# A change to a kernel

A Trainium2 kernel in raw Bass. Each change is traced through the code before it is run; then its result is given, and at the end why.

## The inputs

From the reference program:

~~~python
kernel_name = 'mk_cond_resid_d2_seqx_r2_b4e9fa'
~~~

The reference program's inputs, by name, type and shape:

~~~text
x: float32 [8, 512, 512]
cond_256: float32 [8, 128]
mask_SxS_bk1: bool [512, 512]
L0_cond_Wq: float32 [512, 512]
L0_cond_Wk: float32 [512, 512]
L0_cond_Wv: float32 [512, 512]
L0_cond_Wo: float32 [512, 512]
L0_cond_rms_scale: float32 [512]
L0_cond_Wc: float32 [1024, 128]
L0_cond_bc: float32 [1024]
L1_cond_q_right: float32 [4, 128]
L1_cond_spectral_gate: float32 [1, 1, 1, 128]
~~~

## The kernel

This version passes the check below. Parts that the changes do not touch are left out, as marked.

~~~python
from contextlib import ExitStack
import concourse.bass as bass
from concourse import mybir
ALU = mybir.AluOpType
ACT = mybir.ActivationFunctionType
AX_X = mybir.AxisListType.X
F32 = mybir.dt.float32
F32R = mybir.dt.float32r
BF16 = mybir.dt.bfloat16
U8 = mybir.dt.uint8
P = 128
B, S, E = 8, 512, 512
H, D = 16, 32
C = 128
KC = E // P
TC = S // P
HG = P // D
NG = H // HG
U = B * NG
TILES = TC * HG
N = U * TILES
RING, SLOTS = 12, HG + 1
EARLY = ((4, range(0, 3)), (5, range(3, 6)), (6, range(6, 9)))
EARLY_END = 9
SCORE_AHEAD, MASK_AHEAD, EXP_AHEAD = 7, 5, 2
SCORE_BANKS, TURN_BANKS = 3, 3
ALL, PARTS = tuple(range(TC)), ((0, 1), (2,), (3,))
GROUPS = [(u, ALL) for u in range(U - 2)] + [(u, part) for part in PARTS for u in (U - 2, U - 1)]
V = len(GROUPS)
ORDER = [(v, u, i, c) for v, (u, chunks) in enumerate(GROUPS) for i in range(HG) for c in chunks]
SIZE = [HG * len(chunks) for _, chunks in GROUPS]
FIRST = [sum(SIZE[:v]) for v in range(V + 1)]
KIND = ["early"] * NG + ["whole"] * (U - 2 - NG) + ["half"] * 2 + ["part"] * 4
GROUP_OF = {(u, c): v for v, (u, chunks) in enumerate(GROUPS) for c in chunks}
VALUES_AT = {'early': 1, 'whole': 1, 'half': 1, 'part': 1}
INVERT_AT = {'early': 0, 'whole': 0, 'half': 0, 'part': 0}
SPREAD_AT = {'half': 1, 'part': 1}
SCALE_OUT_AT = {'early': 1, 'whole': 1, 'half': 2, 'part': 1}
NORM_AT = {'early': 3, 'whole': 3, 'half': 4, 'part': 2}
HI_AT = {'half': 6, 'part': 3}
LO_AT = {'half': 6, 'part': 3}
MASKS = {'early': (2, 1, 1, 0, 0, 3, 1, 1, 1, 0, 2, 1, 1, 1, 1, 0), 'whole': (2, 1, 1, 0, 0, 3, 1, 1, 1, 0, 2, 1, 1, 1, 1, 0), 'half': (0, 1, 2, 2, 1, 1, 1, 0), 'part': (1, 1, 1, 1)}
EXPS = {'early': (0, 5, 2, 0, 0, 0, 2, 0, 2, 1, 0, 0, 3, 1, 0, 0), 'whole': (0, 5, 2, 0, 0, 0, 2, 0, 2, 1, 0, 0, 3, 1, 0, 0), 'half': (0, 2, 1, 1, 1, 2, 0, 1), 'part': (0, 2, 1, 1)}
BY_ACT = {'early': '0101010101010101', 'whole': '0101010101010101', 'half': '01010011', 'part': '0101'}
BY_ACT = "".join(BY_ACT[kind] for kind in KIND)
HELD_AT = {c: [(c, at) for at in (3, 4, 4, 6, 6, 8, 9, 10, 10, 12, 13, 14)] for c in range(TC)}
HELD_OUT = {(c + 1, 1): c for c in range(TC)}
CHUNKS, LATE = TC * B - 2, (TC * B - 2, TC * B - 1)
POOL_GROUPS, LATE_X = U - 3, TC * (B - 1)
PROJECT_AT = {m: [(m + NG, at) for at in (3, 4, 4, 6, 6, 8, 9, 10, 10, 12, 13, 14)] for m in range(LATE_X - 2)}
PROJECT_AT[LATE_X - 2] = [(U - 2, at) for at in (3, 3, 4, 4, 4, 4, 5, 5, 5, 6, 6, 7)]
PROJECT_AT[LATE_X - 1] = [(U - 1, at) for at in (3, 3, 4, 4, 4, 4, 5, 5, 6, 6, 6, 7)]
PROJECT_AT[LATE_X] = [(U, at) for at in (2, 2, 2, 2, 3, 3, 3, 3, 4, 4, 4, 4)]
PROJECT_AT[LATE_X + 1] = [(U + 1, at) for at in (3, 3, 3, 3, 3, 4, 4, 4, 4, 4, 5, 5)]
PROJECT_AT[LATE_X + 2] = [(U + 2, at) for at in (3, 3, 3, 3, 3, 3, 4, 4, 4, 6, 6, 6)]
LATE_SHIFTS = {U - 2: (LATE_X - 2,), U - 1: (LATE_X - 1, LATE_X), U: (LATE_X + 1,), U + 1: (LATE_X + 2,), U + 2: (LATE_X + 3,), U + 3: ()}
SQUARE = {(m + NG + 1, 0): m for m in range(LATE_X)} | {(U + 1, 1): LATE_X, (U + 2, 2): LATE_X + 1}
RESCALE = {(m + NG + 1, 1): m for m in range(LATE_X)} | {(U + 1, 2): LATE_X, (U + 2, 3): LATE_X + 1}
RESIDUAL = {(m + NG + 1, 1 if m < LATE_X - 2 else 3): m for m in range(LATE_X)} | {(U + 1, 3): LATE_X, (U + 3, 0): LATE_X + 1}
WARM = 10
MASKED = 1e30
QSCALE = -float(D) ** -0.5
RMS_EPS, NORM_EPS = 1e-6, 1e-8
def f32(ap):
    return ap.bitcast(F32)
class Rows:
    def __init__(self, nc, ctx, scr):
        self.q = ctx.enter_context(nc.sbuf_tensor("q_rows", [P, 2, HG, S], F32R))
        self.k = ctx.enter_context(nc.sbuf_tensor("k_rows", [P, 2, HG, S], F32R))
        self.q_in = [ctx.enter_context(nc.semaphore(f"q_in{i}")) for i in range(2)]
        self.k_in = [ctx.enter_context(nc.semaphore(f"k_in{i}")) for i in range(2)]
        self.last_k_in = ctx.enter_context(nc.semaphore("last_k_in"))
        self.scr = scr
    def load_q(self, sp, u, r):
        sp.dma_start(f32(self.q[r * D:(r + 1) * D, u % 2]),
                     self.scr["q"][u, r % 2].rearrange("(i d) t -> d i t", d=D)).then_inc(self.q_in[u % 2], 16)
    def load_k(self, sp, u, r):
        sp.dma_start(f32(self.k_of(u)[r * D:(r + 1) * D]),
                     self.scr["k"][u, r // 2].rearrange("(i d) t -> d i t", d=D)).then_inc(
                         self.last_k_in if u == U - 1 else self.k_in[u % 2], 16)
    def k_of(self, u):
        return self.last_k if u == U - 1 else self.k[:, u % 2]
class Scores:
    def __init__(self, nc, ctx, rows, mask_bias, probs, score_ps):
        self.rows, self.mask_bias, self.probs, self.ps = rows, mask_bias, probs, score_ps
        self.den = ctx.enter_context(nc.sbuf_tensor("den", [P, 2, HG, TC], F32))
        self.least = ctx.enter_context(nc.sbuf_tensor("least", [P, 32], F32))
        self.scored, self.masked, self.exped, self.turned, self.inverted, self.spread, self.passed = [
            ctx.enter_context(nc.semaphore(n))
            for n in ("scored", "masked", "exped", "turned", "inverted", "spread", "passed")]
    def score(self, pe, n):
        v, u, i, c = ORDER[n]
        if n == FIRST[v]:
            pe.wait_ge(self.rows.q_in[u % 2], 64 * (u // 2 + 1))
            if u == U - 1:
                pe.wait_ge(self.rows.last_k_in, 64)
            else:
                pe.wait_ge(self.rows.k_in[u % 2], 64 * (u // 2 + 1))
        if n >= SCORE_BANKS:
            pe.wait_ge(self.masked, n - SCORE_BANKS + 1)
        pe.matmul(self.ps[:, n % SCORE_BANKS, :], self.rows.q[:, u % 2, i, c * P:(c + 1) * P], self.rows.k_of(u)[:, i, :],
                  start=True, stop=True).then_inc(self.scored, 1)
    def mask(self, dve, n):
        v, u, i, c = ORDER[n]
        dve.wait_ge(self.scored, n + 1)
        if n >= RING:
            dve.wait_ge(self.turned, n - RING + 1)
        dve.sem_inc(self.passed, 1)
        dve.tensor_tensor_reduce(self.probs[:, n % RING, :], self.ps[:, n % SCORE_BANKS, :], self.mask_bias[:, c, :], 1.0,
                                 3e38, ALU.add, ALU.min, self.least[:, n % 32:n % 32 + 1]).then_inc(self.masked, 1)
    def exp(self, act, n):
        v, u, i, c = ORDER[n]
        act.wait_ge(self.masked, n + 1)
        if n == FIRST[v] and v >= 2:
            act.wait_ge(self.inverted, v - 1)
        act.activation(self.probs[:, n % RING, :], self.probs[:, n % RING, :], ACT.Exp,
                       bias=self.least[:, n % 32:n % 32 + 1], scale=-1.0,
                       accum_out=self.den[:, v % 2, i, c:c + 1]).then_inc(self.exped, 1)
class Kept:
    def __init__(self, nc, ctx):
        def sb(name, shape, dt):
            return ctx.enter_context(nc.sbuf_tensor(name, shape, dt))
        self.o_hi = sb("o_hi", [P, 2, NG, S], F32R)
        self.o_lo = sb("o_lo", [P, 2, NG, S], F32R)
        self.values = sb("v_sb", [P, 2, TC, E], F32R)
        self.mod = sb("mod_b", [P, 2, 2 * E], F32)
        self.v_in = [ctx.enter_context(nc.semaphore(f"v_in{i}")) for i in range(2)]
        self.x_hi, self.x_lo = self.o_hi, self.o_lo
        self.w_hi_q, self.w_hi_v = self.values[:, 0], self.values[:, 1]
        self.w_lo_v = self.mod[:, :, :].rearrange("p b (k e) -> p (b k) e", e=E).bitcast(F32R)
def projections(nc, held, block, banks, xT, wT, scr, raw, setup, rows, scores, late, kept, done, wo_hi, wo_lo, mask,
                condT, cond, wcT, bc, rms_scale, q_right, gate, mod_scr, mask_bias, rot, ident):
    with ExitStack() as ctx:
        def sb(name, shape, dt):
            return ctx.enter_context(nc.sbuf_tensor(name, shape, dt))
        def sem(name):
            return held.enter_context(nc.semaphore(name))
# ... lines 138 to 187 left out
        VT, QKT = TC, 2 * NG
        TASKS = VT + QKT
        W_ORDER = (2, 0, 1, 3)
        LOADED = 16 * 8
        @block.sync
        def _(sp):
            def load_x(b, p):
                sp.dma_start(x_raw[p], xT[b].rearrange("(k p) t -> p k t", p=P)).then_inc(x_in[p], 16)
            def load_w(n):
                sp.dma_start(w_raw[n % 2], wT[W_ORDER[n]].rearrange("(k p) e -> p k e", p=P)).then_inc(w_in[n % 2], 16)
# ... lines 198 to 216 left out
            def store_v(b, c):
                sp.wait_ge(v_copied, VT * b + c + 1)
                sp.dma_start(scr["v"][b, c], v_out[:, c, :]).then_inc(v_stored[c], 16)
            def store_qk(b, which, g):
                sp.wait_ge(qk_lo_ready, QKT * b + NG * which + g + 1)
                to = scr["qk"[which]][b * NG + g]
                sp.dma_start(to[0], late[:, g, :]).then_inc(qk_stored[g], 16)
                sp.dma_start(to[1], late[:, 4 + g, :]).then_inc(qk_stored[g], 16)
# ... lines 225 to 258 left out
        def _(act):
            def split_w(n):
                act.wait_ge(w_in[n % 2], 16)
                act.activation(w_hi[W_ORDER[n]][:, :, :], w_raw[n % 2], ACT.Copy).then_inc(w_hi_ready, 1)
            def split_x(b, p):
                act.wait_ge(x_in[p], 8 * (b + p))
                if not (isinstance(b, int) and b < 2):
                    act.wait_ge(projected, TASKS * (b - 1))
                act.activation(x_hi[:, p], x_raw[p], ACT.Copy).then_inc(x_hi_ready, 1)
            def batch(b, p, more, first=False, last=False):
                tiles_of_v = 0 if last else VT
                for c in range(tiles_of_v):
                    act.wait_ge(projected, TASKS * b + c + 1)
                    if not first:
                        act.wait_ge(v_stored[c], 16 * b)
                    act.activation(v_out[:, c, :], proj[:, c, :], ACT.Copy).then_inc(v_copied, 1)
                if first:
                    split_w(2)
                for m in range(QKT):
                    act.wait_ge(projected, TASKS * b + tiles_of_v + m + 1)
                    if not (first and m < 4):
                        act.wait_ge(qk_stored[m % 4], 64 * b + 32 * (m // 4))
                    act.activation(qk_hi[m % 4], proj[:, m % 4, :], ACT.Copy,
                                   scale=QSCALE if m < NG else 1.0).then_inc(qk_hi_ready, 1)
                    if first and m == NG - 1:
                        act.wait_ge(loaded, LOADED)
                        act.activation(c_sig[:, :], cT[:, :], ACT.Exp, scale=-1.0).then_inc(sig_exp, 1)
                    if m == (NG if first else 1) and more:
                        split_x(b + 1, 1 - p)
                    for after, tiles in EARLY:
                        for n in tiles if last and m == after + 1 else ():
                            scores.exp(act, n)
            act.dma_start(x_raw[0][:, 0], xT[0, 0:P, :]).then_inc(first_x_in[0], 16)
            for k in range(KC):
                act.wait_ge(first_w_in[k], 16)
                act.activation(w_hi[2][:, k], w_raw[0][:, k], ACT.Copy).then_inc(first_hi, 1)
                act.wait_ge(first_x_in[k], 16)
                act.activation(x_hi[:, 0, k], x_raw[0][:, k], ACT.Copy).then_inc(first_hi, 1)
            for k in range(KC):
                act.wait_ge(second_w_in[k], 16)
                act.activation(w_hi[0][:, k], w_raw[1][:, k], ACT.Copy).then_inc(second_hi, 1)
            batch(0, 0, True, first=True)
            with act.Fori(1, B - 2, 2) as b:
                batch(b, 1, True)
                batch(b + 1, 0, True)
            batch(B - 1, 1, False, last=True)
        @block.vector
        def _(dve):
            def split_w(n):
                dve.wait_ge(w_hi_ready, n - 1)
                dve.tensor_tensor(w_lo[W_ORDER[n]][:, :, :], w_raw[n % 2], f32(w_hi[W_ORDER[n]][:, :, :]),
                                  ALU.subtract).then_inc(w_lo_ready, 1)
            def split_x(b, p):
                dve.wait_ge(x_hi_ready, b)
                dve.tensor_tensor(x_lo[:, p], x_raw[p], f32(x_hi[:, p]), ALU.subtract).then_inc(x_lo_ready, 1)
            done = [0]
            def link(ins):
                done[0] += 1
                ins.then_inc(dve_step, 1)
                dve.wait_ge(dve_step, done[0])
            def mask_and_gate():
# ... lines 320 to 325 left out
                link(dve.tensor_scalar(row_nan[:, :], row_nan[:, :], 0.0, None, ALU.mult))
                dve.tensor_reduce(nan_part[:, :], row_nan[:, :], AX_X, ALU.add).then_inc(nan_ready, 1)
                dve.wait_ge(sig_exp, 1)
                link(dve.tensor_scalar(c_sig[:, :], c_sig[:, :], 1.0, None, ALU.add))
# ... lines 330 to 364 left out
            link(dve.tensor_tensor(mod[:, E:], mod_ps[0:B, 1, :], bc8[:, E:], ALU.add))
            dve.scalar_tensor_tensor(mod[:, E:], mod[:, E:], 1.0, rms8[:, :], ALU.add, ALU.mult).then_inc(mod_ready, 1)
            batch(B - 2, 0, True)
            batch(B - 1, 1, False, last=True)
        @block.tensor
        def _(pe):
            def warm():
                pe.wait_ge(warm_set, 1)
                for _ in range(WARM):
                    last = pe.matmul(banks[:, 7, :], mask_bias[:, 0, 0:P], mask_bias[:, 0, :], start=True, stop=True)
                last.then_inc(warmed, 1)
# ... lines 376 to 392 left out
            def passes(out, hi, lo, other_hi, other_lo, second=False):
                for k in range(KC):
                    if second:
                        pe.wait_ge(second_lo, k + 1)
                    pe.matmul(out, hi(k), other_hi(k), start=(k == 0), stop=False)
                    pe.matmul(out, hi(k), other_lo(k), start=False, stop=False)
                    last = pe.matmul(out, lo(k), other_hi(k), start=False, stop=(k == KC - 1))
                last.then_inc(projected, 1)
# ... lines 401 to 441 left out
        def _(pool):
            done = [0]
            def link(ins):
                done[0] += 1
                ins.then_inc(pool_step, 1)
                pool.wait_ge(pool_step, done[0])
            pool.memset(ones8[:, :], 1.0).then_inc(nan_ready, 1)
            pool.memset(neg_half[:, :], -0.5)
            link(pool.memset(ident[:, :], 0.0))
            link(pool.affine_select(out=ident[:, :], in_=ident[:, :], compare_op=ALU.not_equal, fill=1.0,
                                    base=0, pattern=[[-1, P]], channel_multiplier=1))
            pool.wait_ge(loaded, LOADED)
            link(pool.tensor_tensor(square[:, :, :], quat[:, :, :], quat[:, :, :], ALU.mult))
            link(pool.tensor_tensor(square[:, 0:4, :], square[:, 0:4, :], square[:, 4:8, :], ALU.add))
            pool.tensor_tensor(square[:, 4:6, :], square[:, 0:2, :], square[:, 2:4, :], ALU.add)
            link(pool.tensor_tensor(square[:, 6:8, :], square[:, 8:10, :], square[:, 10:12, :], ALU.add))
            sums = square[:, 4:8, :].rearrange("p (q h) d -> p q h d", h=2)
            link(pool.tensor_tensor(square[:, 0:2, :], sums[:, :, 0, :], sums[:, :, 1, :], ALU.add))
            link(pool.tensor_scalar(square[:, 0:2, :], square[:, 0:2, :], 1.0, NORM_EPS, ALU.mult, ALU.add))
            link(pool.tensor_tensor(square[:, 2:4, :], square[:, 0:2, :],
                                    neg_half[:, :].unsqueeze(2).to_broadcast([P, 2, C]), ALU.pow))
            pool.tensor_tensor(quat[:, 0:4, :], quat[:, 0:4, :],
                               square[:, 2, :].unsqueeze(1).to_broadcast([P, 4, C]), ALU.mult)
            link(pool.tensor_tensor(square[:, 8, :], square[:, 3, :], gate_b[:, :], ALU.mult))
            link(pool.tensor_tensor(quat[:, 8:12, :], quat[:, 8:12, :],
                                    square[:, 8, :].unsqueeze(1).to_broadcast([P, 4, C]), ALU.mult))
            by_left = [[(0, 1), (1, -1), (2, -1), (3, -1)], [(1, 1), (0, 1), (3, -1), (2, 1)],
                       [(2, 1), (3, 1), (0, 1), (1, -1)], [(3, 1), (2, -1), (1, 1), (0, 1)]]
            by_right = [[(0, 1), (1, 1), (2, 1), (3, 1)], [(1, -1), (0, 1), (3, -1), (2, 1)],
                        [(2, -1), (3, 1), (0, 1), (1, -1)], [(3, -1), (2, -1), (1, 1), (0, 1)]]
            pool.wait_ge(w_in[1], 16)
            link(pool.tensor_copy(w_hi[3][:, :, :], w_raw[1]))
            link(pool.tensor_tensor(w_lo[3][:, :, :], w_raw[1], f32(w_hi[3][:, :, :]), ALU.subtract))
            pool.wait_ge(w_lo_ready, 1)
            for i in range(4):
                for k in range(4):
                    q, sign = by_left[i][k]
                    pool.tensor_scalar(left[:, k, i, :], quat[:, q, :], float(sign), 0.0, ALU.mult, ALU.add)
            for k in range(4):
                for j in range(4):
                    q, sign = by_right[k][j]
                    last = pool.tensor_scalar(right[:, k, j, :], quat[:, 8 + q, :], float(sign), 0.0, ALU.mult, ALU.add)
            link(last)
            for k in range(4):
                to = rot if k == 0 else term
                for j in range(4):
                    last = pool.tensor_tensor(to[:, j], left[:, k], right[:, k, j, :].unsqueeze(1).to_broadcast([P, 4, C]),
                                              ALU.mult)
                link(last)
                if k > 0:
                    link(pool.tensor_tensor(rot[:, :, :, :], rot[:, :, :, :], term[:, :, :, :], ALU.add))
            for i in range(4):
                last = pool.tensor_scalar(rot[:, i, i, :], rot[:, i, i, :], 1.0, 1.0, ALU.mult, ALU.add)
            last.then_inc(rot_ready, 1)
def attention(nc, held, block, banks, x, scr, rows, scores, late, late_x, kept, done, mod_scr, out, rot, ident, wo_hi,
              wo_lo):
    with ExitStack() as ctx:
        def sb(name, shape, dt=F32):
            return ctx.enter_context(nc.sbuf_tensor(name, shape, dt))
        def sem(name):
            return held.enter_context(nc.semaphore(name))
        probs, den = scores.probs, scores.den
        scored, masked, exped, turned = scores.scored, scores.masked, scores.exped, scores.turned
# ... lines 505 to 508 left out
        turned_probs = sb("turned_probs", [P, SLOTS, TC, S])
# ... lines 510 to 523 left out
        mix = late[:, 0:4, :]
        acc = late[:, 6:8, :]
        turn_ps, value_ps, y_ps = [banks[:, j, :] for j in (0, 1, 4)], banks[:, 2, :], banks[:, 3, :]
        late_ps = banks[:, 5:8, :]
# ... lines 528 to 534 left out
        valued, normed = sem("valued"), sem("normed")
# ... lines 536 to 543 left out
        mixing = sem("mixing")
        paired = sem("paired")
        rotated = sem("rotated")
        PLACES = []
# ... lines 548 to 552 left out
        PLACE = {what: at for at, what in enumerate(PLACES)}
        def by_act(n):
            return BY_ACT[n] == "1"
        def outs(eng, n):
            return BY_ACT[:n + 1].count("1" if eng == "act" else "0")
        def turn_bank(what, n):
            return turn_ps[PLACE[what, n] % TURN_BANKS]
        def bank_free(pe, what, n):
            at = PLACE[what, n] - TURN_BANKS
            kind, n = PLACES[at] if at >= 0 else (None, 0)
            if kind == "scale":
                pe.wait_ge(scale_out, n + 1)
            elif kind == "tile" and by_act(n):
                pe.wait_ge(out_act, outs("act", n))
            elif kind == "tile":
                pe.wait_ge(out_dve, outs("dve", n))
        def span(chunks):
            return slice(chunks[0] * P, (chunks[-1] + 1) * P)
        def take_waits(eng):
            eng.sem_inc(passed, 1)
        def rotation_products(eng, to, chunk):
            return eng.tensor_tensor(to.rearrange("p j (i d) -> p j i d", i=4), rot[:, :, :, :],
                                     chunk.rearrange("p (j d) -> p j d", j=4).unsqueeze(2).to_broadcast([P, 4, 4, C]),
                                     ALU.mult)
        rows.last_k = values_and_k[:, 0]
        late_mix = [probs[:, 4 * j:4 * j + 4, :] for j in range(2)]
        late_out = [turned_probs[:, 3, j, :] for j in range(2)]
        late_in = [sem(f"late_in{c}") for c in range(TC)]
        late_stored = [sem(f"late_stored{j}") for j in range(2)]
        late_squared, late_scaled, late_rstd_ready = sem("late_squared"), sem("late_scaled"), sem("late_rstd_ready")
        late_mean, late_summed, late_mixed = sem("late_mean"), sem("late_summed"), sem("late_mixed")
        late_paired, late_added, late_rotated = sem("late_paired"), sem("late_added"), sem("late_rotated")
        def x_of(m):
            return late_x[:, m % TC] if m >= LATE_X else x_s[:, m % 2]
        def y_of(m):
            return y_ps if m < CHUNKS else late_ps[:, m - CHUNKS, :]
        @block.sync
        def _(sp):
            def load_unit(u):
                if u >= 2:
                    sp.wait_ge(scored, TILES * (u - 1))
                for r in range(4):
                    rows.load_q(sp, u, r)
                    if u < U - 1:
                        rows.load_k(sp, u, r)
            def load_v(b):
                if b >= 2:
                    sp.wait_ge(valued, NG * (b - 1))
                if b == B - 1:
                    sp.wait_ge(held_stored, 16 * TC)
                sp.dma_start(v_sb[:, b % 2], scr["v"][b].rearrange("c p e -> p c e")).then_inc(v_in[b % 2], 16)
            def load_mod(b):
                if b >= 2:
                    sp.wait_ge(summed, TC * (b - 1))
                sp.dma_start(mod[:, b % 2], mod_scr[b].partition_broadcast(P)).then_inc(mod_in[b % 2], 16)
            def load_x(b, c):
                if TC * b + c >= 2:
                    sp.wait_ge(rotated, TC * b + c - 1)
                sp.dma_start(x_s[:, c % 2], x[b, c * P:(c + 1) * P, :]).then_inc(x_in[c % 2], 16)
            def store(m):
                b, c = m // TC, m % TC
                sp.wait_ge(rotated, m + 1)
                sp.dma_start(out[b, c * P:(c + 1) * P, :], acc[:, c % 2]).then_inc(stored[c % 2], 16)
            def store_held(c):
                sp.wait_ge(held_copied, c + 1)
                sp.dma_start(scr["v"][B - 1, c], scaled[:, :]).then_inc(held_stored, 16)
# ... lines 619 to 621 left out
            for v, (u, chunks) in enumerate(GROUPS):
# ... lines 623 to 627 left out
                if 1 <= v <= NG:
                    store_held(v - 1)
                if NG <= v < NG + LATE_X:
                    load_x(v // NG - 1, v % NG)
                if v >= NG + 2:
                    store(v - NG - 2)
                if u + 2 < U:
                    load_unit(u + 2)
                if v == U - 4:
                    sp.wait_ge(valued, NG * (B - 1))
                    for r in range(4):
                        rows.load_k(sp, U - 1, r)
# ... lines 640 to 643 left out
                if v == U - 3:
                    for c in range(TC):
                        sp.dma_start(late_x[:, c], x[B - 1, c * P:(c + 1) * P, :]).then_inc(late_in[c], 16)
            for m in range(V - NG - 2, CHUNKS):
                store(m)
            for j, m in enumerate(LATE):
                sp.wait_ge(late_rotated, j + 1)
                sp.dma_start(out[m // TC, m % TC * P:(m % TC + 1) * P, :], late_out[j]).then_inc(late_stored[j], 16)
            for j in range(2):
                sp.wait_ge(stored[j], 16 * len(range(j, CHUNKS, 2)))
            for j in range(2):
                sp.wait_ge(late_stored[j], 16)
        @block.tensor
        def _(pe):
            def turn(n):
                pe.wait_ge(exped, n + 1)
                if n < 2:
                    pe.wait_ge(qk_lo_ready, 2 * NG * B - 2 + n)
                bank_free(pe, "tile", n)
                for j in range(TC):
                    last = pe.transpose(turn_bank("tile", n)[:, j * P:(j + 1) * P], probs[:, n % RING, j * P:(j + 1) * P],
                                        ident[:, :])
                last.then_inc(turned, 1)
            def turn_scale(v):
                pe.wait_ge(spread, v + 1)
                bank_free(pe, "scale", v)
                for c in GROUPS[v][1]:
                    last = pe.transpose(turn_bank("scale", v)[:, c * P:(c + 1) * P],
                                        inv_d[:, c].rearrange("p i d -> p (i d)"), ident[:, :])
                last.then_inc(scale_turned, 1)
            def values(v, part):
                u, chunks = GROUPS[v]
                b, g, cols = u // NG, u % NG, span(chunks)
                if part == 0 and v % NG == 0:
                    pe.wait_ge(v_in[b % 2], 16 * (b // 2 + 1))
                if part == 0:
                    if v == 0:
                        pe.wait_ge(qk_lo_ready, 2 * NG * B)
                    pe.wait_ge(out_act, outs("act", FIRST[v + 1] - 1))
                    pe.wait_ge(out_dve, outs("dve", FIRST[v + 1] - 1))
                    if v > 0:
                        pe.wait_ge(normed if v <= POOL_GROUPS else o_ready, v)
                for i in range(HG):
                    h = HG * g + i
                    last = pe.matmul(value_ps[i * D:(i + 1) * D, cols], v_sb[:, b % 2, part, h * D:(h + 1) * D],
                                     turned_probs[:, (HG * u + i) % SLOTS, part, cols],
                                     start=(part == 0), stop=(part == TC - 1))
                if part == TC - 1:
                    last.then_inc(valued, 1)
            def held_values(c, part):
                k, way = part // 3, part % 3
# ... lines 695 to 704 left out
            def project(m, part):
                b, c = m // TC, m % TC
                k, way = part // 3, part % 3
                if way == 0:
                    pe.wait_ge(o_ready, GROUP_OF[NG * b + k, c] + 1)
                if part == 0 and m == 0:
                    pe.wait_ge(held_copied, TC)
                if part == 0 and 0 < m < CHUNKS:
                    pe.wait_ge(scaled_ready, m)
                if part == 0 and m >= CHUNKS:
                    pe.wait_ge(masked, N)
                t = slice(c * P, (c + 1) * P)
                left = o_lo if way == 2 else o_hi
                right = wo_lo if way == 1 else wo_hi
                last = pe.matmul(y_of(m), left[:, b % 2, k, t], right[:, k, :], start=(part == 0), stop=(part == 11))
                if part == 11:
                    last.then_inc(y_ready, 1)
# ... lines 722 to 739 left out
                values(V - 1, part)
            turn_scale(V - 1)
            for part in range(12):
                project(LATE[1], part)
            pe.wait_ge(late_mixed, 1)
            for k in range(4):
                last = pe.matmul(turn_ps[0], ident[:, :], late_mix[0][:, k, :], start=(k == 0), stop=(k == 3))
            last.then_inc(late_added, 1)
        @block.vector
        def _(dve):
            def invert(v):
                dve.wait_ge(exped, FIRST[v + 1])
                chunks = slice(GROUPS[v][1][0], GROUPS[v][1][-1] + 1)
                if v > 0:
                    dve.wait_ge(spread, v)
                dve.reciprocal(inv[:, :, chunks], den[:, v % 2, :, chunks]).then_inc(inverted, 1)
            def move_out(n):
                v, u, i, c = ORDER[n]
                h = HG * u + i
                dve.wait_ge(turned, n + 1)
                if h >= SLOTS:
                    dve.wait_ge(valued, GROUP_OF[(h - SLOTS) // HG, c] + 1)
                dve.tensor_copy(turned_probs[:, h % SLOTS, :, c * P:(c + 1) * P],
                                turn_bank("tile", n).rearrange("p (j t) -> p j t", j=TC)).then_inc(out_dve, 1)
            def norm(v):
                cols = span(GROUPS[v][1])
                dve.wait_ge(valued, v + 1)
                dve.wait_ge(scale_out, v + 1)
                if v > 0:
                    dve.wait_ge(o_ready, v)
                to = o_T if v < POOL_GROUPS else value_ps
                dve.tensor_tensor(to[:, cols], value_ps[:, cols], inv_T[:, cols], ALU.mult).then_inc(normed, 1)
            def split_lo(v):
                u, chunks = GROUPS[v]
                b, g, cols = u // NG, u % NG, span(chunks)
                dve.wait_ge(o_hi_ready, v + 1)
                dve.tensor_tensor(o_lo[:, b % 2, g, cols], value_ps[:, cols], f32(o_hi[:, b % 2, g, cols]),
                                  ALU.subtract).then_inc(o_ready, 1)
            def held_out(c):
                dve.wait_ge(held_made, c + 1)
                if c > 0:
                    dve.wait_ge(held_stored, 16 * c)
                dve.tensor_copy(scaled[:, :], y_ps).then_inc(held_copied, 1)
            def rescale(m):
                b = m // TC
                if m == 0:
                    dve.wait_ge(held_stored, 16 * TC)
                if m % TC == 0:
                    dve.wait_ge(mod_in[b % 2], 16 * (b // 2 + 1))
                dve.wait_ge(squared, m + 1)
                if m > 0:
                    dve.wait_ge(summed, m)
                dve.tensor_tensor(scaled[:, :], y_of(m), mod[:, b % 2, E:], ALU.mult).then_inc(scaled_ready, 1)
            def residual(m):
                c = m % TC
                dve.wait_ge(scaled_ready, m + 1)
                dve.wait_ge(rstd_ready, m + 1)
                dve.wait_ge(shifted, m + 1)
                dve.scalar_tensor_tensor(x_of(m), scaled[:, :], rstd[:, c % 2:c % 2 + 1], x_of(m),
                                         ALU.mult, ALU.add).then_inc(summed, 1)
            def late_rescale(j):
                y = y_of(LATE[j])
                dve.wait_ge(late_squared, j + 1)
                dve.tensor_tensor(y, y, mod[:, 1, E:], ALU.mult).then_inc(late_scaled, 1)
            def late_residual(j):
                y = y_of(LATE[j])
                dve.wait_ge(late_scaled, j + 1)
                dve.wait_ge(late_rstd_ready, j + 1)
                dve.wait_ge(shifted, LATE[j] + 1)
                dve.scalar_tensor_tensor(y, y, late_rstd[:, j:j + 1], x_of(LATE[j]), ALU.mult, ALU.add).then_inc(
                    late_summed, 1)
            def late_products(j):
                dve.wait_ge(turned, N)
                dve.wait_ge(late_summed, j + 1)
                rotation_products(dve, late_mix[j], y_of(LATE[j])).then_inc(late_mixed, 1)
            for c in range(TC):
                dve.wait_ge(v_stored[c], 16 * (B - 1))
            dve.wait_ge(mod_stored, 16)
            masks = MASK_AHEAD
            for n, (v, u, i, c) in enumerate(ORDER):
# ... lines 820 to 828 left out
                if (v, t) in RESCALE:
                    rescale(RESCALE[v, t])
                if (v, t) in RESIDUAL:
                    residual(RESIDUAL[v, t])
                if t == NORM_AT[KIND[v]] and v > 0:
                    norm(v - 1)
                if v > POOL_GROUPS and t == LO_AT[KIND[v]]:
                    split_lo(v - 1)
                if not by_act(n - 1) and n > 0:
                    move_out(n - 1)
            invert(V - 1)
            late_rescale(0)
            late_residual(0)
            late_products(0)
            norm(V - 1)
            split_lo(V - 1)
            late_rescale(1)
            late_residual(1)
            late_products(1)
            mix = late_mix[1]
            dve.wait_ge(late_mixed, 2)
            dve.tensor_tensor(mix[:, 0:2, :], mix[:, 0:2, :], mix[:, 2:4, :], ALU.add).then_inc(late_paired, 1)
            dve.wait_ge(late_paired, 1)
            dve.wait_ge(valued, V)
            dve.wait_ge(late_rotated, 1)
            dve.tensor_tensor(late_out[1], mix[:, 0, :], mix[:, 1, :], ALU.add).then_inc(late_rotated, 1)
        @block.scalar
        def _(act):
            def move_out(n):
                v, u, i, c = ORDER[n]
                h = HG * u + i
                act.wait_ge(turned, n + 1)
                if h >= SLOTS:
                    act.wait_ge(valued, GROUP_OF[(h - SLOTS) // HG, c] + 1)
                act.activation(turned_probs[:, h % SLOTS, :, c * P:(c + 1) * P],
                               turn_bank("tile", n).rearrange("p (j t) -> p j t", j=TC),
                               ACT.Copy).then_inc(out_act, 1)
            def spread_inverse(v):
                chunks = slice(GROUPS[v][1][0], GROUPS[v][1][-1] + 1)
                act.wait_ge(inverted, v + 1)
                act.wait_ge(scale_turned, v)
                act.activation(inv_d[:, chunks], inv[:, :, chunks].rearrange("p i c -> p c i").unsqueeze(3)
                               .to_broadcast([P, len(GROUPS[v][1]), HG, D]), ACT.Copy).then_inc(spread, 1)
            def move_scale(v):
                cols = span(GROUPS[v][1])
                act.wait_ge(scale_turned, v + 1)
                if v > 0:
                    act.wait_ge(normed, v)
                act.activation(inv_T[:, cols], turn_bank("scale", v)[:, cols], ACT.Copy).then_inc(scale_out, 1)
            def split_hi(v):
                u, chunks = GROUPS[v]
                b, g, cols = u // NG, u % NG, span(chunks)
                act.wait_ge(normed, v + 1)
                act.activation(o_hi[:, b % 2, g, cols], value_ps[:, cols], ACT.Copy).then_inc(o_hi_ready, 1)
            def square(m):
                c = m % TC
                act.wait_ge(y_ready, m + 1)
                if m > 0:
                    act.wait_ge(squared, m)
                if m >= 2:
                    act.wait_ge(mean_ready, m - 1)
                act.activation(junk[:, :], y_of(m), ACT.Square,
                               accum_out=sum_sq[:, c % 2:c % 2 + 1]).then_inc(squared, 1)
            def late_square(j):
                act.wait_ge(y_ready, LATE[j] + 1)
                act.wait_ge(squared, CHUNKS)
                if j > 0:
                    act.wait_ge(late_squared, j)
                act.activation(junk[:, :], y_of(LATE[j]), ACT.Square,
                               accum_out=late_sum_sq[:, j:j + 1]).then_inc(late_squared, 1)
# ... lines 899 to 902 left out
            for n, (v, u, i, c) in enumerate(ORDER):
                t = n - FIRST[v]
                for _ in range(EXPS[KIND[v]][t]):
                    if EARLY_END <= exps < N:
                        scores.exp(act, exps)
                    exps += 1
                if (v, t) in SQUARE:
                    square(SQUARE[v, t])
                if v > POOL_GROUPS and t == SPREAD_AT[KIND[v]]:
                    spread_inverse(v - 1)
                if t == SCALE_OUT_AT[KIND[v]] and v > 0:
                    move_scale(v - 1)
                if v > POOL_GROUPS and t == HI_AT[KIND[v]]:
                    split_hi(v - 1)
                if by_act(n - 1) and n > 0:
                    move_out(n - 1)
            late_square(0)
            move_out(N - 1)
            spread_inverse(V - 1)
            move_scale(V - 1)
            split_hi(V - 1)
            late_square(1)
            act.wait_ge(valued, V)
            act.wait_ge(late_added, 1)
            act.activation(late_out[0], turn_ps[0], ACT.Copy).then_inc(late_rotated, 1)
        @block.gpsimd
        def _(pool):
            def spread_inverse(u):
                pool.wait_ge(inverted, u + 1)
                if u > 0:
                    pool.wait_ge(scale_turned, u)
                pool.tensor_copy(inv_d[:, :, :, :], inv[:, :, :].rearrange("p i c -> p c i").unsqueeze(3)
                                 .to_broadcast([P, TC, HG, D])).then_inc(spread, 1)
            def split(u):
                b, g = u // NG, u % NG
                if g == 0 and b >= 2:
                    pool.wait_ge(y_ready, TC * (b - 1))
                pool.wait_ge(normed, u + 1)
                take_waits(pool)
                pool.tensor_copy(o_hi[:, b % 2, g, :], o_T[:, :]).then_inc(o_hi_ready, 1)
                pool.wait_ge(o_hi_ready, u + 1)
                pool.tensor_tensor(o_lo[:, b % 2, g, :], o_T[:, :], f32(o_hi[:, b % 2, g, :]),
                                   ALU.subtract).then_inc(o_ready, 1)
            def shift(m):
                b, c = m // TC, m % TC
                if c == 0:
                    pool.wait_ge(mod_in[b % 2], 16 * (b // 2 + 1))
                if m >= LATE_X:
                    pool.wait_ge(late_in[c], 16)
                else:
                    pool.wait_ge(x_in[c % 2], 16 * (m // 2 + 1))
                pool.tensor_tensor(x_of(m), x_of(m), mod[:, b % 2, 0:E], ALU.add).then_inc(shifted, 1)
            def rms(m):
                c = m % TC
                pool.wait_ge(squared, m + 1)
                take_waits(pool)
                pool.tensor_scalar(mean_sq[:, c % 2:c % 2 + 1], sum_sq[:, c % 2:c % 2 + 1], 1.0 / E, RMS_EPS,
                                   ALU.mult, ALU.add).then_inc(mean_ready, 1)
                pool.wait_ge(mean_ready, m + 1)
                if m >= 2:
                    pool.wait_ge(summed, m - 1)
                pool.tensor_tensor(rstd[:, c % 2:c % 2 + 1], mean_sq[:, c % 2:c % 2 + 1], neg_half[:, :],
                                   ALU.pow).then_inc(rstd_ready, 1)
            def late_rms(j):
                to = late_rstd[:, j:j + 1]
                pool.wait_ge(late_squared, j + 1)
                pool.tensor_scalar(to, late_sum_sq[:, j:j + 1], 1.0 / E, RMS_EPS, ALU.mult, ALU.add).then_inc(late_mean, 1)
                pool.wait_ge(late_mean, j + 1)
                pool.tensor_tensor(to, to, neg_half[:, :], ALU.pow).then_inc(late_rstd_ready, 1)
            def rotate(m):
                c = m % TC
                pool.wait_ge(summed, m + 1)
                if m >= 2:
                    pool.wait_ge(stored[c % 2], 16 * (m // 2))
                if m >= 1:
                    pool.wait_ge(rotated, m)
                rotation_products(pool, mix, x_of(m)).then_inc(mixing, 1)
                if m == CHUNKS - 1:
                    late_rms(0)
                pool.wait_ge(mixing, m + 1)
                pool.tensor_tensor(mix[:, 0:2, :], mix[:, 0:2, :], mix[:, 2:4, :], ALU.add).then_inc(paired, 1)
                pool.wait_ge(paired, m + 1)
                pool.tensor_tensor(acc[:, c % 2], mix[:, 0, :], mix[:, 1, :], ALU.add).then_inc(rotated, 1)
            pool.wait_ge(turned, 1)
            pool.memset(neg_half[:, :], -0.5).then_inc(half_set, 1)
            pool.wait_ge(half_set, 1)
            for v in range(V):
                if 0 < v <= POOL_GROUPS:
                    spread_inverse(v - 1)
                if NG < v <= NG + CHUNKS:
                    rms(v - NG - 1)
                if 0 < v <= POOL_GROUPS:
                    split(v - 1)
# ... lines 996 to 1000 left out
                else:
                    for m in LATE_SHIFTS[v]:
                        shift(m)
                    if v <= NG + CHUNKS:
                        rotate(v - NG - 1)
            late_rms(1)
def program(nc, x, xT, cond, condT, mask, wT, rms_scale, wcT, bc, q_right, gate, out):
    scr = {n: nc.dram_tensor(f"{n}_scratch", (B * NG, 2, P, S), F32, kind="Internal").ap() for n in "qk"}
    scr["v"] = nc.dram_tensor("v_scratch", (B, TC, P, E), F32, kind="Internal").ap()
    mod_scr = nc.dram_tensor("mod_scratch", (B, 2 * E), F32, kind="Internal").ap()
    with ExitStack() as ctx:
        wo_hi = ctx.enter_context(nc.sbuf_tensor("wo_hi", [P, KC, E], F32R))
        wo_lo = ctx.enter_context(nc.sbuf_tensor("wo_lo", [P, KC, E], F32R))
        mask_bias = ctx.enter_context(nc.sbuf_tensor("mask_bias", [P, TC, S], BF16))
        rot = ctx.enter_context(nc.sbuf_tensor("rot", [P, 4, 4, C], F32))
        ident = ctx.enter_context(nc.sbuf_tensor("ident", [P, P], F32))
        with nc.sbuf_tensor("raw", [P, 4, KC, S], F32) as raw:
            pass
        with nc.sbuf_tensor("over_q_and_k", [P, 3, KC, S], F32), nc.sbuf_tensor("late_x", [P, TC, E], F32) as late_x:
            pass
        rows = Rows(nc, ctx, scr)
        late = ctx.enter_context(nc.sbuf_tensor("late", [P, 8, 512], F32))
        with nc.sbuf_tensor("setup", [P, RING * S], F32) as setup:
            pass
        probs = ctx.enter_context(nc.sbuf_tensor("probs", [P, RING, S], F32))
        banks = ctx.enter_context(nc.psum_tensor("banks", [P, 8, 512], F32))
        kept = Kept(nc, ctx)
        scores = Scores(nc, ctx, rows, mask_bias, probs, banks[:, 8 - SCORE_BANKS:8, :])
        projected, qk_lo_ready, mod_stored = [ctx.enter_context(nc.semaphore(n))
                                              for n in ("projected", "qk_lo_ready", "mod_stored")]
        v_stored = [ctx.enter_context(nc.semaphore(f"v_stored{i}")) for i in range(4)]
        qk_stored = [ctx.enter_context(nc.semaphore(f"qk_stored{i}")) for i in range(4)]
        done = projected, qk_lo_ready, v_stored, qk_stored, mod_stored
        block = ctx.enter_context(nc.Block())
        projections(nc, ctx, block, banks, xT, wT, scr, raw, setup, rows, scores, late, kept, done, wo_hi, wo_lo, mask,
                    condT, cond, wcT, bc, rms_scale, q_right, gate, mod_scr, mask_bias, rot, ident)
        attention(nc, ctx, block, banks, x, scr, rows, scores, late, late_x, kept, done, mod_scr, out, rot, ident, wo_hi,
                  wo_lo)
def kernel(**inputs):
# ... lines 1040 to 1042 left out
    def laid(a):
        return np.ascontiguousarray(a)
# ... lines 1045 to 1062 left out
    dram = {n: nc.dram_tensor(f"in_{n}", a.shape, mybir.dt.from_np(a.dtype), kind="ExternalInput").ap()
            for n, a in arrays.items()}
    out = nc.dram_tensor("out_0", (B, S, E), F32, kind="ExternalOutput").ap()
# ... lines 1066 to 1071 left out
~~~

## The check

Each version is built for the chip and then run in the instruction-level simulator with its race detector on. The run must end, and the outputs must be finite and agree with the reference within bounds. A version can fail by a data race, a semaphore race, a deadlock, NaN or inf, wrong values, a read of memory that it has not written, or a refusal by the build. The simulator fills memory that was never written with NaN and refuses most reads of bytes that still belong to an earlier tile.

## Change 1, to the kernel above

~~~diff
--- before.py
+++ after.py
@@ -45,7 +45,7 @@
 BY_ACT = "".join(BY_ACT[kind] for kind in KIND)
 HELD_AT = {c: [(c, at) for at in (3, 4, 4, 6, 6, 8, 9, 10, 10, 12, 13, 14)] for c in range(TC)}
 HELD_OUT = {(c + 1, 1): c for c in range(TC)}
-CHUNKS, LATE = TC * B - 2, (TC * B - 2, TC * B - 1)
+CHUNKS, LATE = TC * B - 3, (TC * B - 3, TC * B - 2, TC * B - 1)
 POOL_GROUPS, LATE_X = U - 3, TC * (B - 1)
 PROJECT_AT = {m: [(m + NG, at) for at in (3, 4, 4, 6, 6, 8, 9, 10, 10, 12, 13, 14)] for m in range(LATE_X - 2)}
 PROJECT_AT[LATE_X - 2] = [(U - 2, at) for at in (3, 3, 4, 4, 4, 4, 5, 5, 5, 6, 6, 7)]
@@ -54,9 +54,12 @@
 PROJECT_AT[LATE_X + 1] = [(U + 1, at) for at in (3, 3, 3, 3, 3, 4, 4, 4, 4, 4, 5, 5)]
 PROJECT_AT[LATE_X + 2] = [(U + 2, at) for at in (3, 3, 3, 3, 3, 3, 4, 4, 4, 6, 6, 6)]
 LATE_SHIFTS = {U - 2: (LATE_X - 2,), U - 1: (LATE_X - 1, LATE_X), U: (LATE_X + 1,), U + 1: (LATE_X + 2,), U + 2: (LATE_X + 3,), U + 3: ()}
-SQUARE = {(m + NG + 1, 0): m for m in range(LATE_X)} | {(U + 1, 1): LATE_X, (U + 2, 2): LATE_X + 1}
-RESCALE = {(m + NG + 1, 1): m for m in range(LATE_X)} | {(U + 1, 2): LATE_X, (U + 2, 3): LATE_X + 1}
-RESIDUAL = {(m + NG + 1, 1 if m < LATE_X - 2 else 3): m for m in range(LATE_X)} | {(U + 1, 3): LATE_X, (U + 3, 0): LATE_X + 1}
+SQUARE = {(m + NG + 1, 0): m for m in range(LATE_X)} | {(U + 1, 1): LATE_X}
+RESCALE = {(m + NG + 1, 1): m for m in range(LATE_X)} | {(U + 1, 2): LATE_X}
+RESIDUAL = {(m + NG + 1, 1 if m < LATE_X - 2 else 3): m for m in range(LATE_X)} | {(U + 1, 3): LATE_X}
+LATE_SQUARE = {(U + 2, 3): 0}
+LATE_RESCALE = {(U + 3, 1): 0}
+LATE_RESIDUAL = {(U + 3, 2): 0}
 WARM = 10
 MASKED = 1e30
 QSCALE = -float(D) ** -0.5
@@ -575,17 +578,18 @@
                                      chunk.rearrange("p (j d) -> p j d", j=4).unsqueeze(2).to_broadcast([P, 4, 4, C]),
                                      ALU.mult)
         rows.last_k = values_and_k[:, 0]
-        late_mix = [probs[:, 4 * j:4 * j + 4, :] for j in range(2)]
-        late_out = [turned_probs[:, 3, j, :] for j in range(2)]
+        late_mix = [probs[:, 4 * j:4 * j + 4, :] for j in (2, 0, 1)]
+        late_out = [turned_probs[:, 3, j, :] for j in range(3)]
         late_in = [sem(f"late_in{c}") for c in range(TC)]
-        late_stored = [sem(f"late_stored{j}") for j in range(2)]
+        late_stored = [sem(f"late_stored{j}") for j in range(3)]
         late_squared, late_scaled, late_rstd_ready = sem("late_squared"), sem("late_scaled"), sem("late_rstd_ready")
         late_mean, late_summed, late_mixed = sem("late_mean"), sem("late_summed"), sem("late_mixed")
-        late_paired, late_added, late_rotated = sem("late_paired"), sem("late_added"), sem("late_rotated")
+        late_paired, late_added, late_pool_paired = sem("late_paired"), sem("late_added"), sem("late_pool_paired")
+        late_done = [sem(f"late_done{j}") for j in range(3)]
         def x_of(m):
             return late_x[:, m % TC] if m >= LATE_X else x_s[:, m % 2]
         def y_of(m):
-            return y_ps if m < CHUNKS else late_ps[:, m - CHUNKS, :]
+            return y_ps if m <= CHUNKS else late_ps[:, m - CHUNKS, :]
         @block.sync
         def _(sp):
             def load_unit(u):
@@ -647,11 +651,11 @@
             for m in range(V - NG - 2, CHUNKS):
                 store(m)
             for j, m in enumerate(LATE):
-                sp.wait_ge(late_rotated, j + 1)
+                sp.wait_ge(late_done[j], 1)
                 sp.dma_start(out[m // TC, m % TC * P:(m % TC + 1) * P, :], late_out[j]).then_inc(late_stored[j], 16)
             for j in range(2):
                 sp.wait_ge(stored[j], 16 * len(range(j, CHUNKS, 2)))
-            for j in range(2):
+            for j in range(3):
                 sp.wait_ge(late_stored[j], 16)
         @block.tensor
         def _(pe):
@@ -709,9 +713,9 @@
                     pe.wait_ge(o_ready, GROUP_OF[NG * b + k, c] + 1)
                 if part == 0 and m == 0:
                     pe.wait_ge(held_copied, TC)
-                if part == 0 and 0 < m < CHUNKS:
+                if part == 0 and 0 < m <= CHUNKS:
                     pe.wait_ge(scaled_ready, m)
-                if part == 0 and m >= CHUNKS:
+                if part == 0 and m > CHUNKS:
                     pe.wait_ge(masked, N)
                 t = slice(c * P, (c + 1) * P)
                 left = o_lo if way == 2 else o_hi
@@ -740,10 +744,10 @@
                 values(V - 1, part)
             turn_scale(V - 1)
             for part in range(12):
-                project(LATE[1], part)
-            pe.wait_ge(late_mixed, 1)
+                project(LATE[2], part)
+            pe.wait_ge(late_mixed, 2)
             for k in range(4):
-                last = pe.matmul(turn_ps[0], ident[:, :], late_mix[0][:, k, :], start=(k == 0), stop=(k == 3))
+                last = pe.matmul(turn_ps[1], ident[:, :], late_mix[1][:, k, :], start=(k == 0), stop=(k == 3))
             last.then_inc(late_added, 1)
         @block.vector
         def _(dve):
@@ -809,7 +813,7 @@
                 dve.scalar_tensor_tensor(y, y, late_rstd[:, j:j + 1], x_of(LATE[j]), ALU.mult, ALU.add).then_inc(
                     late_summed, 1)
             def late_products(j):
-                dve.wait_ge(turned, N)
+                dve.wait_ge(turned, N - HG * (2 - j))
                 dve.wait_ge(late_summed, j + 1)
                 rotation_products(dve, late_mix[j], y_of(LATE[j])).then_inc(late_mixed, 1)
             for c in range(TC):
@@ -830,6 +834,10 @@
                     rescale(RESCALE[v, t])
                 if (v, t) in RESIDUAL:
                     residual(RESIDUAL[v, t])
+                if (v, t) in LATE_RESCALE:
+                    late_rescale(LATE_RESCALE[v, t])
+                if (v, t) in LATE_RESIDUAL:
+                    late_residual(LATE_RESIDUAL[v, t])
                 if t == NORM_AT[KIND[v]] and v > 0:
                     norm(v - 1)
                 if v > POOL_GROUPS and t == LO_AT[KIND[v]]:
@@ -837,21 +845,21 @@
                 if not by_act(n - 1) and n > 0:
                     move_out(n - 1)
             invert(V - 1)
-            late_rescale(0)
-            late_residual(0)
             late_products(0)
+            late_rescale(1)
             norm(V - 1)
+            late_residual(1)
             split_lo(V - 1)
-            late_rescale(1)
-            late_residual(1)
             late_products(1)
-            mix = late_mix[1]
-            dve.wait_ge(late_mixed, 2)
+            late_rescale(2)
+            late_residual(2)
+            late_products(2)
+            mix = late_mix[2]
+            dve.wait_ge(late_mixed, 3)
             dve.tensor_tensor(mix[:, 0:2, :], mix[:, 0:2, :], mix[:, 2:4, :], ALU.add).then_inc(late_paired, 1)
             dve.wait_ge(late_paired, 1)
             dve.wait_ge(valued, V)
-            dve.wait_ge(late_rotated, 1)
-            dve.tensor_tensor(late_out[1], mix[:, 0, :], mix[:, 1, :], ALU.add).then_inc(late_rotated, 1)
+            dve.tensor_tensor(late_out[2], mix[:, 0, :], mix[:, 1, :], ALU.add).then_inc(late_done[2], 1)
         @block.scalar
         def _(act):
             def move_out(n):
@@ -908,6 +916,8 @@
                     exps += 1
                 if (v, t) in SQUARE:
                     square(SQUARE[v, t])
+                if (v, t) in LATE_SQUARE:
+                    late_square(LATE_SQUARE[v, t])
                 if v > POOL_GROUPS and t == SPREAD_AT[KIND[v]]:
                     spread_inverse(v - 1)
                 if t == SCALE_OUT_AT[KIND[v]] and v > 0:
@@ -916,15 +926,15 @@
                     split_hi(v - 1)
                 if by_act(n - 1) and n > 0:
                     move_out(n - 1)
-            late_square(0)
             move_out(N - 1)
             spread_inverse(V - 1)
+            late_square(1)
             move_scale(V - 1)
             split_hi(V - 1)
-            late_square(1)
+            late_square(2)
             act.wait_ge(valued, V)
             act.wait_ge(late_added, 1)
-            act.activation(late_out[0], turn_ps[0], ACT.Copy).then_inc(late_rotated, 1)
+            act.activation(late_out[1], turn_ps[1], ACT.Copy).then_inc(late_done[1], 1)
         @block.gpsimd
         def _(pool):
             def spread_inverse(u):
@@ -977,8 +987,8 @@
                 if m >= 1:
                     pool.wait_ge(rotated, m)
                 rotation_products(pool, mix, x_of(m)).then_inc(mixing, 1)
-                if m == CHUNKS - 1:
-                    late_rms(0)
+                if LATE_X - 1 <= m < CHUNKS - 1:
+                    rms(m + 1)
                 pool.wait_ge(mixing, m + 1)
                 pool.tensor_tensor(mix[:, 0:2, :], mix[:, 0:2, :], mix[:, 2:4, :], ALU.add).then_inc(paired, 1)
                 pool.wait_ge(paired, m + 1)
@@ -989,7 +999,7 @@
             for v in range(V):
                 if 0 < v <= POOL_GROUPS:
                     spread_inverse(v - 1)
-                if NG < v <= NG + CHUNKS:
+                if NG < v <= NG + LATE_X:
                     rms(v - NG - 1)
                 if 0 < v <= POOL_GROUPS:
                     split(v - 1)
@@ -1003,7 +1013,15 @@
                         shift(m)
                     if v <= NG + CHUNKS:
                         rotate(v - NG - 1)
+            late_rms(0)
             late_rms(1)
+            sums = late_mix[0]
+            pool.wait_ge(late_mixed, 1)
+            pool.tensor_tensor(sums[:, 0:2, :], sums[:, 0:2, :], sums[:, 2:4, :], ALU.add).then_inc(late_pool_paired, 1)
+            pool.wait_ge(late_pool_paired, 1)
+            pool.wait_ge(valued, V)
+            pool.tensor_tensor(late_out[0], sums[:, 0, :], sums[:, 1, :], ALU.add).then_inc(late_done[0], 1)
+            late_rms(2)
 def program(nc, x, xT, cond, condT, mask, wT, rms_scale, wcT, bc, q_right, gate, out):
     scr = {n: nc.dram_tensor(f"{n}_scratch", (B * NG, 2, P, S), F32, kind="Internal").ap() for n in "qk"}
     scr["v"] = nc.dram_tensor("v_scratch", (B, TC, P, E), F32, kind="Internal").ap()
~~~

### Trace

1. Hunks in the diff's order.
 - `CHUNKS, LATE`: 30 becomes 29, and LATE goes from (30, 31) to (29, 30, 31).
 - `SQUARE`, `RESCALE` and `RESIDUAL` lose chunk 29; `LATE_SQUARE`, `LATE_RESCALE` and `LATE_RESIDUAL` are new.
 - `late_mix` becomes probs slots 8-11, 0-3, 4-7; `late_out` takes three sub-slots of turned_probs slot 3; there are three `late_stored`; `late_rotated` is replaced by `late_pool_paired` and `late_done[3]`.
 - `y_of`: chunk 29 uses `y_ps` (bank 3), 30 uses bank 6, 31 uses bank 7.
 - Sync tail: late stores wait `late_done[j]`.
 - `project`: the boundary tests move; the final PE sum goes into `turn_ps[1]` from `late_mix[1]`.
 - Vector: `late_products` waits fewer turned tiles; the loop gains late steps; the tail is reordered.
 - Scalar: late_square(0) moves into the loop, (1) and (2) follow.
 - GpSimd: rms(28) moves into rotate(27); late_rms(0..2) and one pool sum follow the loop.

2. Constants. B=8, TC=4, NG=HG=4, U=32, LATE_X=28, POOL_GROUPS=29. GROUPS has 30 whole entries and 3·2 parts, so V=36; KIND agrees with 4+26+2+4. FIRST[30..36] = 480, 488, 496, 500, 504, 508, 512.

3. Are the new probs regions free when written? Tiles 500..503 sit in slots 8..11 (500 % 12 = 8), 504..507 in 0..3, 508..511 in 4..7. `dve.wait_ge(turned, N - HG * (2 - j))` gives 504, 508, 512. Each value covers exactly the last tiles of the region that j writes, and `turned` is on the last transpose of a tile.

4. Bank 3 for chunk 29. project(29) part 0 waits `scaled_ready` 29, the increment from rescale(28) at (33,2), which is the last Vector read of chunk 28 in y_ps; rescale(28) itself waits `squared` 29, so the ScalarE read is over too. late_square(0) waits `y_ready` 30, late_rescale(0) waits `late_squared` 1, late_residual(0) waits `late_scaled` 1, and late_products(0) waits `late_summed` 1. No other printed writer reaches bank 3 after project(29). Chunks 30 and 31 use banks 6 and 7, former score banks, behind `pe.wait_ge(masked, N)`.

5. Does moving rms(28) into rotate(27) jam the Pool queue? At v=32 rms(27) runs, then shift(29), then rotate(27); m=27 meets `LATE_X - 1 <= m < CHUNKS - 1` (27 < 28), so rms(28) waits `squared` 29. That comes from square(28) at (33,1), n=501, after project(28), which needs `scaled_ready` 28 from (32,1) and o_ready up to 32, raised by split_lo(31) at n=499. None of those waits on rotate(27). residual(28) at (33,3) gets rstd_ready 29 and shifted 29 (shift(28) is at v=31). This part advances.

6. Late chain. late_square(0) at (34,3), n=507, needs project(29), scheduled at offsets 3..5 of group 33 (503..505). late_rescale(0) is at n=509 and late_residual(0) at n=510; the latter needs `late_rstd_ready` 1, which Pool gives in late_rms(0) after rotate(28). rotate(28) needs summed 29 from n=503. The Vector queue issued its last mask earlier, since the group masks one per tile with a lead of five, so project(30)'s wait on masked 512 is not behind these steps.

7. PSUM target `turn_ps[1]`. 512 tiles and 36 scales give 548 places; if the last is scale 35, its bank is 547 % 3 = 1. The PE waits `late_mixed` 2, raised by late_products(1), which follows norm(35) on Vector. norm(35) had to wait `scale_out` 36, so ScalarE's read of that bank has completed. The PLACES construction is left out; the last-place assumption matches turn_scale(V - 1) being the last turn printed.

8. Replaced semaphores. `late_done[0]` comes from Pool, [1] from ScalarE, [2] from Vector, each incremented once and waited to 1. All three writers of `late_out` first wait `valued` V, so turned_probs slot 3 is no longer being read. The old wait on late_rotated only ordered increments of a shared count. Pool reads SBUF only, as the Trainium skill requires of an engine with no PSUM access.

9. Now `rotated`, since CHUNKS decides how many rotations Pool makes. In the last arm of its loop, `if v <= NG + CHUNKS: rotate(v - NG - 1)`. With CHUNKS=29 the bound is v ≤ 33: v=5 gives rotate(0), v=20 rotate(15), v=33 rotate(28). v=34 and v=35 give none. Each rotate increments `rotated` once, so the count ends at 29. Before the change the bound was v ≤ 34, ending at 30.

10. Who waits on it? The sync loop still has `if v >= NG + 2: store(v - NG - 2)`, with no CHUNKS bound and untouched by the diff. v=6 gives store(0), waiting 1; v=20 gives store(14), waiting 15; v=34 gives store(28), waiting 29; v=35 gives store(29). The body is `sp.wait_ge(rotated, m + 1)`, so store(29) waits 30.
 The trailing `for m in range(V - NG - 2, CHUNKS)` is range(30, 29), empty, and only ever added stores; it cannot remove the one made in the loop.

11. Could something else supply the thirtieth increment? Chunk 29 now goes through late_mix[0] and raises `late_done[0]`, not `rotated`. Lines 996-1000 are left out, but they are earlier arms of one if/else chain, and rotate(m) for m≥1 itself waits for `rotated` m while store(m) expects m+1; any extra increment would have broken the one-per-chunk count of the passing code. residual(29) is also gone, so rotate(29) would have no `summed` 30. The count stays at 29.

12. Consequence. At v=35 SP blocks for ever at rotated ≥ 30. The three late stores come after it in the same in-order program, so they are never issued, and the block cannot end. The other engines can run out their work, leaving one wait with no increment.

13. Weighing. The late arithmetic, ring slots, banks and per-chunk semaphores traced clean. The sync loop's store(29) against 29 rotations is unsatisfiable on every schedule. No race or bad read was found ahead of it. The forecast is that the run hangs.

Verdict before the run: it deadlocks (chance of passing: 3 in 100).

### Result

The version deadlocked.

~~~text
DeadlockException: Deadlock detected!
simulate(): machine quiescent with 5 timeline(s) still parked — deadlock:
  The program has branches, so an instruction said to be still to come may never run.
  Core 0: SP is stuck at I-2184 (DMACopy, kernel.py:619): rotated (Sem189) is 29 and must be >= 30. Everything found on this core that adds to it has run; PL I-13917 (TensorTensor, kernel.py:995) is the last in program order.
  Core 0: DVE is stuck at I-13947 (EventSemaphore, just after kernel.py:862): barrier_Pool_Activation_PE_DVE_SP_release (Sem97) is 0 and must be >= 1. PL I-13952 (EventSemaphore) would add 4, but comes 1 instruction after I-13951, where PL is stuck.
  Core 0: ACT is stuck at I-13943 (EventSemaphore, just after kernel.py:937): barrier_Pool_Activation_PE_DVE_SP_release (Sem97) is 0 and must be >= 1. PL I-13952 (EventSemaphore) would add 4, but comes 1 instruction after I-13951, where PL is stuck.
  Core 0: PE is stuck at I-13945 (EventSemaphore, just after kernel.py:750): barrier_Pool_Activation_PE_DVE_SP_release (Sem97) is 0 and must be >= 1. PL I-13952 (EventSemaphore) would add 4, but comes 1 instruction after I-13951, where PL is stuck.
  Core 0: PL is stuck at I-13951 (EventSemaphore, just after kernel.py:981): barrier_Pool_Activation_PE_DVE_SP_gather (Sem96) is 3 and must be >= 4. SP I-13948 (Drain) would add 1, but comes 7 instructions after I-2184, where SP is stuck.
~~~

## Trying a fix

Steps 10 to 12 found this fault. SP's instruction I-2184 on `rotated` (Sem189), 29 against 30, is the wait of `store(29)` at v=35. The other four engines are parked at the block's closing barrier, which lacks SP's arrival.

~~~diff
--- before.py
+++ after.py
@@ -634,5 +634,5 @@
                 if NG <= v < NG + LATE_X:
                     load_x(v // NG - 1, v % NG)
-                if v >= NG + 2:
+                if NG + 2 <= v < NG + 2 + CHUNKS:
                     store(v - NG - 2)
                 if u + 2 < U:
~~~

The loop now ends with `store(28)` at v=34, which needs `rotated` 29, and chunk 29 is stored only from `late_out[0]`. The closing waits agree: 15 even and 14 odd stores. Every other engine had already reached the closing barrier. What remains open is the three late DMAs, each behind its own `late_done`, and the values of the rearranged late chunks, which the hung run could not compare. Chance of passing: 93 in 100.

The patched version passed the check.

The passing run confirms that the bound on the store loop ends the deadlock and that the outputs agree with the reference; the patched version was not run on a chip. It cures the fault: the stores by `rotated` now number 29, as the rotations do, and no order is added or part of the change given up. The `range(V - NG - 2, CHUNKS)` loop, range(30, 29), stays as an empty leftover.

## Why change 1 failed

A wait for at least a count can be met only if the program's increments add up to at least that count. The rule comes from the code's counts and the message. Before the change `CHUNKS` was 30: v = 34 gave `rotate(29)`, so the unbounded store line happened to match the rotations. A chip would hang too (not run): the hang page of the Trainium skill names unsatisfiable semaphore waits as a cause of hangs.

The trace in hindsight. The forecast was right, and steps 9 to 11 decided it. One detail of step 9 is false: the printed bound stands in the arm that reads `LATE_SHIFTS[v]`, whose keys are 30 to 35, so that line cannot give rotate(0) at v = 5 or rotate(15) at v = 20; the earlier rotations must come from the left-out lines. The bound v ≤ 33 and the count of 29 stand. Step 11 met left-out lines and bounded them by the one-per-chunk count; the message's final value of 29 settles that doubt. Step 7 assumed the last place from the omitted PLACES lines; the patched version's pass agrees with that but does not show it directly. Steps 3 to 8 found the late arithmetic and its order clean, and the patched version passed with those lines unchanged.

To carry over. When a constant that splits work between a main path and a tail path changes, recount every loop that produces or waits on the per-item semaphore, including a loop whose bound does not name the constant.
